# A change to a kernel

A Trainium2 kernel in raw Bass. Each change is traced through the code before it is run; then its result is given, and at the end why.

## The inputs

The reference program's inputs, by name, type and shape:

~~~text
x: float32 [1, 4096, 512]
ctx_1024: float32 [1, 3202, 512]
itok_BxS2_4_31999: int32 [1, 3202]
ctxb_2048x64: float32 [1, 3202, 64]
L0_xattn_A: float32 [64, 64]
L0_xattn_Bmat: float32 [512, 64]
L0_xattn_Cmat: float32 [64, 512]
L0_xattn_W_in: float32 [512, 512]
L0_xattn_b_in: float32 [512]
L0_xattn_W_qkv: float32 [1536, 512]
L0_xattn_b_qkv: float32 [1536]
L0_xattn_W_o: float32 [512, 512]
L0_xattn_b_o: float32 [512]
L0_xattn_W_prog: float32 [512, 64]
L0_xattn_b_prog: float32 [512]
L0_xattn_g1: float32 [512]
L0_xattn_beta1: float32 [512]
L0_xattn_g2: float32 [512]
L0_xattn_beta2: float32 [512]
~~~

## The kernel

This version passes the check below. Parts that the changes do not touch are left out, as marked.

~~~python
from contextlib import ExitStack
import concourse.bass as bass
from concourse import mybir
F32 = mybir.dt.float32
F32R = mybir.dt.float32r
I32 = mybir.dt.int32
ALU = mybir.AluOpType
ACT = mybir.ActivationFunctionType
AX_X = mybir.AxisListType.X
P = 128
T = 4096
KEYS = 3202
NT = -(-KEYS // P)
KPAD = NT * P
H = 512
FC = H // P
NH = 8
HD = H // NH
SD = 64
EPS = 1e-5
SCALE = HD ** -0.5
GT = 2
GW = GT * P
X_G = T // GW
C_G = KPAD // GW
NG = X_G + C_G
X_SLOTS = 8
OG_SLOTS = 3
LN_SLOTS = 4
QB = 512
QT = QB // P
PAIRS = NH // 2
# ... lines 33 to 53 stand in the diff
    return u > 0 and t % 2 == 1
def tiles_added(u):
    return NJ * max(u - 1, 0)
# ... lines 57 to 63 left out
def ctx_maxima(g):
    if g < 2:
        return []
    if g == C_G - 1:
        return [(0, m) for m in range(21, NM)]
    third = [(1, g - 3)] if 3 <= g < C_G - 2 else [(0, 20)] if g == C_G - 2 else []
# ... lines 70 to 76 stand in the diff
def projected(n):
    return 4 * (n + 1) if n < X_G else 4 * X_G + 6 * (n + 1 - X_G)
def x_slot(n):
# ... lines 80 to 84 left out
def unit(w):
    return w % BLOCKS, PAIR_ORDER[w // BLOCKS]
# ... lines 87 to 96 left out
def b_sum(u, t):
    return 16 * (len(B_TILES) * u + B_TILES.index(t) + 1)
def build(nc, x, ctx, ctxb, w_qkv_t, w_o_t, w_in, bmat, w_prog_t, a_t, cmat, cols, bo_rows, b_prog, out):
    es = ExitStack()
    with es:
        base = -(-nc.sbuf_base // 32) * 32
        es.enter_context(nc.sbuf_tensor("arena", [P, 53200], F32))
        def at(name, shape, offset, dt=F32):
            return nc.alloc_sbuf_tensor_at(name, shape, dt, offset=base + 4 * offset)
        def sem(name):
# ... lines 107 to 112 stand in the diff
        VV = PAIRS * 2 * KPAD
        RR = VV + NT * H
        kk = at("kk", [P, PAIRS, 2, KPAD], 0, F32R)
        v = at("v", [P, NT, H], VV)
        w3 = at("w3", [P, 3, FC, H], VV)
        win_sb = at("win_sb", [P, FC, H], VV + 12 * H)
        b_sb = at("b_sb", [P, FC, SD], VV + 16 * H)
        x_slots = [at("xs0", [P, GT, H], RR + 10240)] \
            + [at(f"xs{i}", [P, GT, H], VV + (18 + 2 * i) * H) for i in (1, 2, 3)] \
            + [at(f"xs{i}", [P, GT, H], (i + 2) * KPAD - 1280) for i in (4, 5)] \
# ... lines 123 to 127 left out
        def wq(lo):
            return kk[:, 0, lo, 0:FC * H].rearrange("p (c n) -> p c n", c=FC)
# ... lines 130 to 133 left out
        qh = [at("qh0", [P, QB], RR + 11264, F32R)] + [at(f"qh{i}", [P, QB], RR + QB * (i - 1), F32R) for i in (1, 2)]
        ql = [at(f"ql{i}", [P, QB], RR + 1024 + QB * i, F32R) for i in (0, 1)]
        sh = [at(f"sh{i}", [P, QB], RR + 2048 + QB * i, F32R) for i in (0, 1)]
        pt = [at(f"pt{i}", [P, 2 * QB], RR + 3072 + 2 * QB * i) for i in range(4)] \
# ... lines 138 to 145 stand in the diff
        acca = [at("acca0", [P, 2 * QB], RR + 9216), at("acca1", [P, 2 * QB], 3072)]
        ost = at("ost", [P, 2, QB], RR + 10240, F32R)
        mx_row = at("mx_row", [P, 2, QT], RR + 11776)
        mx_part = [at("mx_part0", [P, QT, 2, 7], RR + 12032), at("mx_part1", [P, QT, 2, 7], RR + 11784)]
        shift_row = at("shift_row", [2 * QT, P], RR + 11840, F32R)
        qx = at("qx", [P, QB], RR + 12096, F32R)
        oraw = at("oraw", [P, QB], RR + 12096)
        lnb = at("lnb", [P, 64], RR + 11968)
# ... lines 154 to 162 left out
        ones = at("ones", [P, HD], RR + 12864)
        w_u = at("w_u", [P, FC, SD], RR + 12928)
        col = at("col", [P, 8, FC], RR + 13184)
        small = at("small", [P, 48], RR + 13216)
        stats = small[:, 0:12].rearrange("p (t s) -> p t s", t=GT)
        mv = small[:, 12:16].rearrange("p (t s) -> p t s", t=GT)
        ve = small[:, 16:18]
        yi = small[:, 18:20].bitcast(I32)
        ya = at("ya", [P, LN_SLOTS, GT], RR + 11776)
# ... lines 172 to 178 stand in the diff
        og = at("og", [P, OG_SLOTS, 2, FC, GW], 6656, F32R)
        xb = at("xb", [P, 2, GT, H], 16896)
        bo = at("bo", [P, H], 18944)
        bvb = at("bvb", [P, FC, P], 19456)
        x1_first = at("x1_first", [P, 10 * GT, H], 19968)
        x1_last = at("x1_last", [P, 6 * GT, H], 0)
# ... lines 185 to 219 left out
        ps = es.enter_context(nc.psum_tensor("ps", [P, 8, 512], F32))
        cols_loaded = sem("cols_loaded"); w_loaded = [sem("wq_loaded"), sem("wk_loaded"), sem("wv_loaded")]
        win_loaded = sem("win_loaded")
        consts = sem("consts"); ones_set = sem("ones_set")
        bias_mm = sem("bias_mm"); bias_ready = sem("bias_ready")
        wu_mm = sem("wu_mm"); wu_raw = sem("wu_raw"); cu_mm = sem("cu_mm"); wu_ready = sem("wu_ready")
        wq_hi = sem("wq_hi"); wq_lo = sem("wq_lo"); w_scaled = sem("w_scaled"); wkv_hi = sem("wkv_hi"); wkv_lo = sem("wkv_lo")
        xs_loaded = [sem(f"xs_loaded_{i}") for i in range(X_SLOTS)]
        ln_step = sem("ln_step"); ln_ready = sem("ln_ready"); normed = sem("normed"); turned = sem("turned")
        n_hi = sem("n_hi"); n_ready = sem("n_ready"); proj_done = sem("proj_done")
        q_hi = sem("q_hi"); q_ready = sem("q_ready"); q_stored = [sem("q_stored_0"), sem("q_stored_1")]
        k_stored = sem("k_stored"); k_loaded = sem("k_loaded")
# ... lines 232 to 238 stand in the diff
        den_taken = sem("den_taken"); den8_loaded = sem("den8_loaded"); rden_ready = sem("rden_ready")
        rden_stored = sem("rden_stored"); rdenb_loaded = sem("rdenb_loaded"); o_taken = sem("o_taken"); o_scaled = sem("o_scaled")
        o_hi = sem("o_hi"); o_lo = sem("o_lo"); o_stored = sem("o_stored")
        wo_loaded = sem("wo_loaded"); bo_loaded = sem("bo_loaded"); wo_hi = sem("wo_hi"); wo_lo = sem("wo_lo")
        bvb_ready = sem("bvb_ready"); bo_mm = sem("bo_mm"); bo_ready = sem("bo_ready")
        og_loaded = [sem(f"og_loaded_{i}") for i in range(OG_SLOTS)]; x2_loaded = [sem("x2_loaded_0"), sem("x2_loaded_1")]
        xb_ready = sem("xb_ready"); y_done = sem("y_done"); x1_ready = sem("x1_ready")
        ln2_ready = sem("ln2_ready"); normed2 = sem("normed2"); n2_turned = sem("n2_turned"); n2t_ready = sem("n2t_ready")
        u_done = sem("u_done"); u_ready = sem("u_ready")
        mod_loaded = sem("mod_loaded"); cb_summed = sem("cb_summed"); mean_mm = sem("mean_mm"); mean_ready = sem("mean_ready")
        mod_mm = sem("mod_mm"); mod_ready = sem("mod_ready")
        c_cleared = sem("c_cleared"); c_hi = sem("c_hi"); c_ready = sem("c_ready")
        z_done = sem("z_done"); silu_done = sem("silu_done"); st_ready = sem("st_ready")
        u_low_ready = sem("u_low_ready"); v_cleared = sem("v_cleared"); v_started = sem("v_started"); seq_set = sem("seq_set"); seq_hi = sem("seq_hi"); seq_lo = sem("seq_lo"); cmp_step = sem("cmp_step"); sums_done = sem("sums_done"); flag_ready = sem("flag_ready"); tick = sem("tick")
        seq_z = sem("seq_z"); seq_silu = sem("seq_silu"); seq_st = sem("seq_st")
        s_hi = sem("s_hi"); s_lo = sem("s_lo"); f_done = sem("f_done"); f_added = sem("f_added"); stored = sem("stored")
# ... lines 255 to 260 left out
        def _(sp):
            def load_xs(n):
                wait(sp, turned, 2 * (x_before(n) + 1))
                src = x.rearrange("(g t p) f -> g p t f", p=P, t=GT)[n] if n < X_G \
                    else ctx.rearrange("(g t p) f -> g p t f", p=P, t=GT)[n - X_G]
                sp.dma_start(xs(n)[:, :, :], src).then_inc(xs_loaded[x_slot(n)], 16)
# ... lines 267 to 278 left out
            def store_k(g):
                for p in (0, 1):
                    sp.wait_ge(k_ready, FC * g + PAIR_ORDER.index(p) + 1)
                    keys = slice(g * GW, (g + 1) * GW)
                    sp.dma_start(k_scratch[p][:, :, keys], kk[:, p, :, keys].bitcast(F32)).then_inc(k_stored, 16)
            def send_shift(w):
                sp.wait_ge(shift_ready, w + 1)
                wait(sp, sh_loaded, 16 * (w - 1))
                wait(sp, shb_loaded, 16 * (w - 2))
                sp.dma_start(m_scratch[w % 2].rearrange("h (q k) -> (h q) k", k=P), shift_row[:, :].bitcast(F32)).then_inc(sh_stored, 16)
                sp.wait_ge(sh_stored, 16 * (w + 1))
                sp.dma_start(sh[w % 2][0:HD + 1:HD, :].bitcast(F32), m_scratch[w % 2]).then_inc(sh_loaded, 16)
            def spread_shift(w):
                wait(sp, shifted, tiles_added(w - 1))
                sp.dma_start(shb[w % 2][:, :, :], m_scratch[w % 2:w % 2 + 1].to_broadcast([P, 2, QB])).then_inc(shb_loaded, 16)
# ... lines 294 to 303 stand in the diff
                for h in (0, 1):
                    sp.dma_start(rdenb[HD * h:HD * (h + 1), :], r_scratch[u % 2, h:h + 1].to_broadcast([HD, QB]))\
                        .then_inc(rdenb_loaded, 16)
            def load_k(pi, part):
                sp.wait_ge(k_stored, 32 * C_G)
# ... lines 309 to 324 left out
            for n in range(X_SLOTS, NG):
# ... lines 326 to 328 left out
                if n == X_SLOTS + X_G + 1:
# ... lines 330 to 333 left out
                    sp.dma_start(qx[:, :].bitcast(F32), q_scratch[b, 0, p]).then_inc(qx_loaded, 16)
                if n - X_SLOTS - 1 >= X_G:
                    store_k(n - X_SLOTS - 1 - X_G)
            for g in range(NG - X_SLOTS - 1 - X_G, C_G - 1):
                store_k(g)
            sp.wait_ge(proj_done, projected(NG - 1) - 2)
            load_ql(0)
            for w in (1, 2):
                load_qh(w)
# ... lines 343 to 348 stand in the diff
                sp.dma_start(o_scratch[b].rearrange("l c p k -> c p l k")[p], ost[:, :, :].bitcast(F32)).then_inc(o_stored, 16)
            def load_og(d):
                for lo in (0, 1):
                    src = o_scratch[d // 2, lo].rearrange("c p k -> p c k")[:, :, (d % 2) * GW:(d % 2 + 1) * GW]
                    sp.dma_start(og[:, d % OG_SLOTS, lo].bitcast(F32), src).then_inc(og_loaded[d % OG_SLOTS], 16)
# ... lines 354 to 356 left out
            sp.wait_ge(k_stored, 32 * C_G)
            for u in range(UNITS):
                wait(sp, scored, NT * u)
# ... lines 360 to 371 left out
                if u == UNITS - 1:
                    sp.wait_ge(o_stored, 16 * (UNITS - BLOCKS + 1))
                    sp.wait_ge(shifted, tiles_added(UNITS - 1))
# ... lines 375 to 380 stand in the diff
                    send_shift(u + 1)
                    spread_shift(u + 1)
                if u > 0:
                    store_o(u - 1)
                if u == UNITS - 1:
                    sp.wait_ge(bo_mm, 1)
# ... lines 387 to 392 stand in the diff
                        sp.wait_ge(o_stored, 16 * (UNITS - BLOCKS + d // 2 + 1))
                    load_og(d)
# ... lines 395 to 415 left out
        def _(pool):
            nc.gpsimd.memset(ident[:, :], 0.0).then_inc(consts, 1)
            pool.wait_ge(consts, 1)
# ... lines 419 to 428 stand in the diff
            for w in (1, 2):
                pool.wait_ge(bias_mm, w + 1)
# ... lines 431 to 441 left out
            def add_tile(u, t):
                n, acc = NT * u + t, accp[u % 2]
                pool.wait_ge(exped, n + 1)
                if t == 0:
                    wait(pool, added_a[u % 2], 16 * (len(A_TILES) + 1) * (u // 2))
                    nc.gpsimd.tensor_copy(acc[:, :], pt[n % PT_SLOTS][:, :]).then_inc(added_p, 1)
                else:
                    pool.wait_ge(added_p, p_sum(u, t) - 1)
                    nc.gpsimd.tensor_tensor(acc[:, :], acc[:, :], pt[n % PT_SLOTS][:, :], ALU.add).then_inc(added_p, 1)
            def send_a(u, t):
                n, acc = NT * u + t, acca[u % 2]
                pool.wait_ge(exped, n + 1)
                if t == A_TILES[0]:
                    wait(pool, sum_spread, u - 1)
                    nc.gpsimd.dma_start(acc[:, :], pt[n % PT_SLOTS][:, :]).then_inc(added_a[u % 2], 16)
                else:
                    pool.wait_ge(added_a[u % 2], a_sum(u, t) - 16)
                    nc.gpsimd.dma_start(acc[:, :], pt[n % PT_SLOTS][:, :], accum_op=ALU.add).then_inc(added_a[u % 2], 16)
            def send_b(u, t):
                n = NT * u + t
                pool.wait_ge(exped, n + 1)
                if t == B_TILES[0]:
                    wait(pool, added_p, P_SUMS * u)
                    nc.gpsimd.dma_start(accb[:, :], pt[n % PT_SLOTS][:, :]).then_inc(added_b, 16)
                else:
                    pool.wait_ge(added_b, b_sum(u, t) - 16)
                    nc.gpsimd.dma_start(accb[:, :], pt[n % PT_SLOTS][:, :], accum_op=ALU.add).then_inc(added_b, 16)
            def add_b(u):
                acc = accp[u % 2]
                pool.wait_ge(added_b, 16 * len(B_TILES) * (u + 1))
                pool.wait_ge(added_p, P_SUMS * (u + 1) - 1)
                nc.gpsimd.tensor_tensor(acc[:, :], acc[:, :], accb[:, :], ALU.add).then_inc(added_p, 1)
            def send_sum(u):
# ... lines 475 to 483 stand in the diff
                nc.gpsimd.tensor_tensor(ost[:, 1], oraw[:, :], ost[:, 0].bitcast(F32), ALU.subtract).then_inc(o_lo, 1)
            def add_bias(d):
                pool.wait_ge(x2_loaded[d % 2], 16 * (d // 2 + 1))
                for t in range(GT):
                    ins = nc.gpsimd.tensor_tensor(xb[:, d % 2, t], xb[:, d % 2, t], bo[:, :], ALU.add)
                ins.then_inc(xb_ready, 1)
            for u in range(UNITS):
                for t in range(NT):
                    if t in A_TILES:
# ... lines 493 to 500 stand in the diff
                        low_o(u - 1)
                    if t == 23 and u == UNITS - 1:
                        pool.wait_ge(bo_ready, 1)
                        for d in (0, 1):
                            add_bias(d)
                add_b(u)
# ... lines 507 to 512 stand in the diff
                    low_o(UNITS - 1)
            for d in range(X_G):
# ... lines 515 to 518 left out
        def _(act):
            def norm(n):
                act.wait_ge(ln_ready, n + 1)
                for t in range(GT):
                    ins = nc.scalar.activation(xs(n)[:, t], xs(n)[:, t], ACT.Identity,
                                               bias=nmr1[:, n // 2 % 2, n % 2 * GT + t:n % 2 * GT + t + 1],
                                               scale=ya1[:, n // 2 % 2, n % 2 * GT + t:n % 2 * GT + t + 1])
# ... lines 526 to 533 left out
            def high_q(n, chunks):
                wait(act, q_stored[n % 2], 32 * (n // 2))
                if n == 0:
                    act.wait_ge(bias_ready, 1)
                for c in chunks:
                    act.wait_ge(proj_done, projected(n - 1) + (c + 1))
                    nc.scalar.activation(q_stage(n % 2, 0)[:, c], ps[:, 2 + c, 0:GW], ACT.Identity,
                                         bias=bqkv[:, 0, c:c + 1]).then_inc(q_hi, 1)
            def take_v(g, t):
                act.wait_ge(proj_done, projected(X_G + g - 1) + ((1, 4)[t] if g < C_G - 1 else (5, 6)[t]))
                nc.scalar.activation(v[:, GT * g + t], ps[:, 7, :], ACT.Copy).then_inc(v_ready, 1)
            def high_k(g, i):
                c = PAIR_ORDER[i]
                act.wait_ge(proj_done, projected(X_G + g - 1) + ((2, 3, 5, 6)[i] if g < C_G - 1 else i + 1))
                nc.scalar.activation(kk[:, c, 0, g * GW:(g + 1) * GW], ps[:, 2 + i % 3, 0:GW], ACT.Identity,
                                     bias=bqkv[:, 1, c:c + 1]).then_inc(k_hi, 1)
            def shift(w):
                act.wait_ge(max_turned, w + 1)
                wait(act, sh_stored, 16 * w)
                nc.scalar.activation(shift_row[:, :], ps[0:2 * QT, turn_bank(w), 0:P], ACT.Copy, scale=-1.0)\
                    .then_inc(shift_ready, 1)
            act.wait_ge(cols_loaded, 16)
            act.wait_ge(w_loaded[0], 16)
            for c in range(FC):
                nc.scalar.activation(wq(0)[:, c], w3[:, 0, c], ACT.Identity, scale=g1[:, c:c + 1]).then_inc(wq_hi, 1)
# ... lines 559 to 561 left out
            for n in range(NG):
# ... lines 563 to 568 left out
                if n < X_G:
                    high_q(n, range(2 if n == 0 else 0, FC))
                    if 5 <= n < 13:
                        w, c = divmod(n - 5, FC)
                        act.wait_ge(w_scaled, n - 4)
                        nc.scalar.activation(wkv[:, w, 0, c], w3[:, w + 1, c], ACT.Copy).then_inc(wkv_hi, 1)
# ... lines 575 to 588 left out
            for i in range(FC):
                high_k(C_G - 1, i)
            shift(0)
            for t in range(GT):
                take_v(C_G - 1, t)
            def exp_tile(u, t):
                n = NT * u + t
                if added(u, t):
                    act.wait_ge(shifted, tiles_added(u) + t // 2 + 1)
# ... lines 598 to 606 stand in the diff
                    else:
                        act.wait_ge(added_p, p_sum(v_, t_))
                elif n >= 4:
                    act.wait_ge(k_stored, 32 * C_G)
# ... lines 611 to 627 stand in the diff
                wait(act, o_stored, 16 * u)
                nc.scalar.activation(ost[:, 0], oraw[:, :], ACT.Copy).then_inc(o_hi, 1)
            for u in range(UNITS):
                for j in range(NJ):
                    exp_tile(u, 2 * j)
                    exp_tile(u, 2 * j + 1)
# ... lines 634 to 639 stand in the diff
                    if j == TURN_STEP and u + 1 < UNITS:
                        shift(u + 1)
                    if u == UNITS - 2 and j in (3, 5, 7, 9):
                        c = (j - 3) // 2
                        act.wait_ge(wo_loaded, 16)
                        nc.scalar.activation(wo_hl[:, 0, c], wo_raw[:, c], ACT.Copy).then_inc(wo_hi, 1)
            take_o(UNITS - 1)
            def norm2(d):
                act.wait_ge(ln2_ready, d + 1)
                wait(act, n2_turned, 2 * (d - 1))
                for t in range(GT):
                    ins = nc.scalar.activation(xn[:, d % 2, t], x1(d)[:, t], ACT.Identity,
                                               bias=nmr[:, d % LN_SLOTS, t:t + 1], scale=ya[:, d % LN_SLOTS, t:t + 1])
                ins.then_inc(normed2, 1)
            def take_n2(d):
                wait(act, u_done, d // 2)
# ... lines 656 to 659 left out
            def take_u(i):
# ... lines 661 to 667 left out
                for a in (0, 1):
                    d = 2 * i + a
                    ins = nc.scalar.activation(u_high[SD:2 * SD, d * GW:(d + 1) * GW], ps[SD * a:SD * (a + 1), 6, 0:GW],
                                               ACT.Identity, bias=cu[a])
                ins.then_inc(u_ready, 1)
            norm2(0)
            for d in range(X_G):
                if d + 1 < X_G:
                    norm2(d + 1)
                if d > 0 and d % 2 == 0:
                    take_u(d // 2 - 1)
# ... lines 679 to 684 stand in the diff
                    act.wait_ge(v_cleared, 1)
                    nc.scalar.activation(v_steps[:, SCAN_FROM, :], v_steps[:, 0, :], ACT.Silu).then_inc(v_started, 1)
                if d == 13:
                    act.wait_ge(mod_ready, 1)
                    act.wait_ge(c_cleared, 1)
                    for rows in (slice(0, SD), slice(SD, 2 * SD)):
                        nc.scalar.activation(c1[rows, :], c_aug[0:SD, :], ACT.Copy)
                    nc.scalar.activation(c2[SD:SD + 1, :], c_aug[SD:SD + 1, :], ACT.Copy).then_inc(c_hi, 1)
# ... lines 693 to 704 left out
            def high_s(d):
                src = s_all[0:SD, d * GW:(d + 1) * GW]
# ... lines 707 to 713 left out
            with act.If(good == 0):
                nc.scalar.activation(su_seq[0:SD, :], u_high[SD:2 * SD, :], ACT.Copy).then_inc(seq_set, 1)
# ... lines 716 to 726 left out
        def _(dve):
# ... lines 728 to 751 left out
            def norm_scale(first, last):
                a, b = first % 2 * GT, last % 2 * GT + GT
                wait(dve, normed, first // 2 * 2 - 2)
# ... lines 755 to 782 left out
            def low_k(g, i):
                c = PAIR_ORDER[i]
                dve.wait_ge(k_hi, FC * g + (i + 1))
                nc.vector.scalar_tensor_tensor(out=kk[:, c, 1, g * GW:(g + 1) * GW], in0=ps[:, 2 + i % 3, 0:GW],
                                               scalar=bqkv[:, 1, c:c + 1],
                                               in1=kk[:, c, 0, g * GW:(g + 1) * GW].bitcast(F32),
                                               op0=ALU.add, op1=ALU.subtract).then_inc(k_ready, 1)
            def take_max(w, m):
                if m == 0:
                    wait(dve, max_ready, w - 1)
# ... lines 793 to 797 left out
                else:
                    a = 2 * (m - (NM - 2))
                    nc.vector.tensor_reduce(mx_part[w % 2][:, a:a + 2, :, 6].rearrange("p q h -> p h q"),
                                            ps[:, b:b + 2, 0:2 * TAIL_N].rearrange("p h (q k) -> p h q k", q=2),
                                            AX_X, ALU.max).then_inc(max_taken, 1)
            def row_max(w):
                dve.wait_ge(max_taken, NM * (w + 1) if w else M_EARLY)
                wait(dve, max_turned, w)
# ... lines 806 to 818 left out
            nc.vector.tensor_tensor(bqkv[:, 0], ps[:, 7, 0:FC], bq, ALU.add).then_inc(bias_ready, 1)
# ... lines 820 to 822 left out
            for n in range(NG):
# ... lines 824 to 833 left out
                if n < X_G:
# ... lines 835 to 846 left out
                    if n == 5:
                        dve.wait_ge(bias_mm, 3)
                        nc.vector.tensor_tensor(bqkv[:, 1:3], ps[:, 7, FC:3 * FC].rearrange("p (w c) -> p w c", w=2),
                                                col[:, 5:7, :], ALU.add).then_inc(bias_ready, 1)
# ... lines 851 to 860 left out
            for i in range(FC):
                take_max(*ctx_maxima(C_G - 1)[i])
                low_k(C_G - 1, i)
            take_max(*ctx_maxima(C_G - 1)[FC])
            row_max(0)
            def add_shift(u, t):
                b = 2 * (t % 2)
                if t == 1:
                    dve.wait_ge(shb_loaded, 16 * u)
                dve.wait_ge(scored, NT * u + t)
# ... lines 871 to 879 stand in the diff
                    .then_inc(wo_lo, 1)
            for u in range(UNITS):
                for j in range(NJ):
                    todo = maxima_of(u, j)
                    for w, m in todo[:1]:
                        take_max(w, m)
                    if added(u, 2 * j + 1):
# ... lines 887 to 893 stand in the diff
                    if u == UNITS - 1 and j < 3:
                        low_wo(j)
                    if u == UNITS - 1 and j == 4:
                        nc.vector.tensor_copy(bvb[:, :, :], bqkv[:, 2, :].rearrange("p (c o) -> p c o", o=1)
                                              .to_broadcast([P, FC, P])).then_inc(bvb_ready, 1)
                    if u == UNITS - 1 and j == 5:
                        low_wo(3)
                    if u == UNITS - 1 and j == 8:
                        dve.wait_ge(bo_mm, 1)
                        dve.wait_ge(bo_loaded, 16)
                        nc.vector.tensor_tensor(bo[:, :], ps[:, 4, :], bo[:, :], ALU.add).then_inc(bo_ready, 1)
            def project(d):
# ... lines 906 to 911 left out
                wait(dve, normed2, d - LN_SLOTS + 1)
                layernorm(d % LN_SLOTS, lambda t: x1(d)[:, t, :], ln2_ready)
            for d in range(X_G):
# ... lines 915 to 917 left out
                if d == 11:
                    dve.wait_ge(o_scaled, UNITS)
# ... lines 920 to 931 left out
                if d == 14:
                    dve.wait_ge(mod_mm, 1)
                    nc.vector.tensor_tensor(c_aug[SD:SD + 1, :], ps[0:1, 7, :], bp[:, :], ALU.add).then_inc(mod_ready, 1)
# ... lines 935 to 941 left out
            nc.vector.tensor_tensor(ends, v_steps[:, LCH - 1, :], u_steps[:, LCH - 1, :], ALU.add).then_inc(cmp_step, 1)
# ... lines 943 to 945 left out
            for k in range(LCH):
# ... lines 947 to 949 left out
                nc.vector.tensor_tensor(s_steps[:, k, :], v_steps[:, k, :], u_steps[:, k, :], ALU.add).then_inc(st_ready, 1)
# ... lines 951 to 953 left out
            nc.vector.tensor_reduce(flag_f[:, 0:1], ps[0:1, 2, 0:NCH], AX_X, ALU.max).then_inc(cmp_step, 1)
# ... lines 955 to 958 left out
            with dve.If(good == 0):
# ... lines 960 to 962 left out
                nc.vector.tensor_tensor(s_all[0:SD, :], v_seq, u_high[SD:2 * SD, :], ALU.add).then_inc(seq_st, 1)
# ... lines 964 to 968 left out
            for d in range(X_G):
                for t in range(GT):
                    dve.wait_ge(f_done, GT * d + (t + 1))
                    nc.vector.tensor_tensor(x1(d)[:, t, :], ps[:, 4 + 2 * (d % 2) + t, :],
                                            x1(d)[:, t, :], ALU.add).then_inc(f_added, 1)
        @block.tensor
        def _(pe):
            mm = nc.tensor.matmul
            PASSES = [(k, a, b) for k in range(FC) for a, b in ((0, 0), (0, 1), (1, 0))]
            def turn(n):
                pe.wait_ge(normed, n + 1)
                wait(pe, n_ready, 2 * n)
# ... lines 981 to 986 left out
            def bias(w, columns):
# ... lines 988 to 994 left out
            def project_q(n, chunks):
                pe.wait_ge(n_ready, 2 * (n + 1))
                for c in chunks:
                    wait(pe, q_ready, FC * (n - 1) + (c + 1))
# ... lines 999 to 1002 left out
            def project_v(n, t):
                g = n - X_G
                wait(pe, v_ready, GT * g + t)
# ... lines 1006 to 1009 left out
            def project_k(n, i):
# ... lines 1011 to 1013 left out
                wait(pe, k_ready, FC * g + 1 if i == 3 else FC * (g - 1) + (4, 2, 3)[i])
                for j, (k, a, b) in enumerate(PASSES):
                    ins = mm(ps[:, 2 + i % 3, 0:GW], wkv[:, 0, a, k, c * P:(c + 1) * P], n_part(n % 2, b)[:, k],
                             start=(j == 0), stop=(j == len(PASSES) - 1))
                ins.then_inc(proj_done, 1)
            def maxima(w, m):
# ... lines 1020 to 1026 stand in the diff
                p, q = k_slot(w), qx if (w, m) in EARLY and w else qh[w % 3]
                for h in (0, 1):
                    r = slice(HD * h, HD * (h + 1))
                    bank = max_bank(w, m) + h
                    if m < NM - 2:
                        a = QB * (m // QT)
                        ins = mm(ps[:, bank, :], q[r, (m % QT) * P:(m % QT + 1) * P], kk[r, p, 0, a:a + QB],
# ... lines 1034 to 1040 left out
            def early_maxima(pairs):
                for w, m in pairs:
                    pe.wait_ge(k_ready, FC * (C_G - 1 if m >= NM - 2 else 2 * (m // QT) + 1) + 1)
                    maxima(w, m)
            def turn_max(w):
                pe.wait_ge(max_ready, w + 1)
                wait(pe, den_taken, w - 1)
                if w == 0:
                    pe.wait_ge(n_ready, 2 * NG)
                nc.tensor.transpose(ps[0:2 * QT, turn_bank(w), 0:P], mx_row[:, :, :].rearrange("p h q -> p (h q)"), ident[:, :])\
                    .then_inc(max_turned, 1)
# ... lines 1052 to 1111 left out
            pe.wait_ge(k_ready, FC * C_G)
            pe.wait_ge(v_ready, GT * C_G)
            pe.wait_ge(shift_ready, 1)
            pe.wait_ge(ones_set, 2)
            rows = (slice(0, HD), slice(HD, 2 * HD))
            def open_tile(u, t):
# ... lines 1118 to 1120 left out
                wait(pe, exped, NT * u + t - 1)
            def shift_scores(u, t, first):
                if t == 0:
                    pe.wait_ge(sh_loaded, 16 * (u + 1))
# ... lines 1125 to 1138 left out
            def score_tile(u, t):
                open_tile(u, t)
                shift_scores(u, t, True)
# ... lines 1142 to 1154 stand in the diff
                if u + 1 < UNITS:
                    pe.wait_ge(shift_ready, u + 2)
                for i in range(4):
                    ins = mm(ps[32 * i:32 * (i + 1), 7, 0:QB // 2], ones[:, 0:32],
                             acca[u % 2][:, i * QB // 2:(i + 1) * QB // 2], start=True, stop=True)
                ins.then_inc(sum_spread, 1)
            def bias_o():
                pe.wait_ge(bvb_ready, 1)
                pe.wait_ge(wo_loaded, 16)
                pe.wait_ge(max_taken, NM * UNITS)
# ... lines 1165 to 1205 left out
            def project(d, t):
                pe.wait_ge(og_loaded[d % OG_SLOTS], 32 * (d // OG_SLOTS + 1))
                wait(pe, x1_ready, GT * (d - 1) + (t + 1))
# ... lines 1209 to 1213 left out
            def turn2(d):
                pe.wait_ge(normed2, d + 1)
                wait(pe, n2t_ready, 2 * d)
# ... lines 1217 to 1222 left out
            def finish(i):
                pe.wait_ge(n2t_ready, 4 * (i + 1))
                wait(pe, u_ready, i)
                if i == 0:
                    pe.wait_ge(o_taken, UNITS)
                for k in range(FC):
                    for a in (0, 1):
# ... lines 1230 to 1235 stand in the diff
                project(d, 0)
                project(d, 1)
            for d in range(X_G):
# ... lines 1239 to 1258 left out
            for k in range(SCAN_FROM, SCAN_TO):
                for h, c in scan_halves():
                    wait(pe, silu_done, 2 * (k - 1 - SCAN_FROM) + (h + 1))
# ... lines 1262 to 1280 left out
            for d in range(X_G):
                pe.wait_ge(s_lo, d + 1)
                for t in range(GT):
                    wait(pe, f_added, GT * (d - 2) + (t + 1))
# ... lines 1285 to 1322 left out
~~~

## The check

Each version is built for the chip and then run in the instruction-level simulator with its race detector on. The run must end, and the outputs must be finite and agree with the reference within bounds. A version can fail by a data race, a semaphore race, a deadlock, NaN or inf, wrong values, a read of memory that it has not written, or a refusal by the build. The simulator fills memory that was never written with NaN and refuses most reads of bytes that still belong to an earlier tile.

## Change 1, to the kernel above

~~~diff
--- before.py
+++ after.py
@@ -33,21 +33,22 @@
 BLOCKS = T // QB
 UNITS = BLOCKS * PAIRS
 NJ = NT // 2
-PAD_SCORE = -2.0 ** 100
 TAIL = 6 * QB
 TAIL_N = KEYS - TAIL
 NM = 6 * QT + 2
 M_LEAD = 4
 M_EARLY = NM + 2 * M_LEAD
+M_ORDER = [*range(2 * M_LEAD), NM - 2, NM - 1, *range(2 * M_LEAD, NM - 2)]
 def maxima_of(u, j):
     first = M_EARLY + 2 * (NJ * u + j)
-    return [(i // NM, i % NM) for i in range(first, min(first + 2, NM * UNITS))]
+    return [(i // NM, M_ORDER[i % NM]) for i in range(first, min(first + 2, NM * UNITS))]
 TURN_STEP = NJ - M_LEAD
 PAIR_ORDER = [2, 3, 0, 1]
 K_PARTS = 4
 A_TILES = [1, 5, 9, 13, 17, 21, 24]
 B_TILES = [3, 7, 11, 15, 19]
-P_TILES = [t for t in range(NT) if t not in A_TILES + B_TILES]
+P_TILES = [t for t in range(NT - 1) if t not in A_TILES + B_TILES]
+TAIL_KEYS = KEYS - (NT - 1) * P
 P_SUMS = len(P_TILES) + 1
 PT_SLOTS = 6
 def added(u, t):
@@ -70,7 +71,7 @@
     return [(0, 2 * (g - 2)), (0, 2 * (g - 2) + 1)] + third
 EARLY = [p for g in range(C_G) for p in ctx_maxima(g)]
 def nth_max(w, m):
-    return EARLY.index((w, m)) if (w, m) in EARLY else NM * w + m
+    return EARLY.index((w, m)) if (w, m) in EARLY else NM * w + M_ORDER.index(m)
 def wait(eng, sem, value):
     if value > 0:
         eng.wait_ge(sem, value)
@@ -107,6 +108,8 @@
             return es.enter_context(nc.semaphore(name))
         q_scratch = nc.dram_tensor("q_scratch", [BLOCKS, 2, PAIRS, P, QB], F32).ap()
         k_scratch = nc.dram_tensor("k_scratch", [2, P, 2, KPAD], F32).ap()
+        t_scratch = nc.dram_tensor("t_scratch", [2, TAIL_KEYS, 2 * QB], F32).ap()
+        v_scratch = nc.dram_tensor("v_scratch", [TAIL_KEYS, H], F32).ap()
         m_scratch = nc.dram_tensor("m_scratch", [2, 2, QB], F32).ap()
         r_scratch = nc.dram_tensor("r_scratch", [2, 2, QB], F32).ap()
         o_scratch = nc.dram_tensor("o_scratch", [BLOCKS, 2, PAIRS, P, QB], F32).ap()
@@ -138,8 +141,10 @@
             + [at(f"pt{i}", [P, 2 * QB], 2 * QB * (i - 4)) for i in (4, 5)]
         accp = [at(f"accp{i}", [P, 2 * QB], RR + 7168 + 2 * QB * i) for i in (0, 1)]
         rdenb = at("rdenb", [P, QB], 2048)
-        den8 = at("den8", [P, 8], 2560)
-        rden8 = at("rden8", [P, 8], 2568)
+        tailb = at("tailb", [P, TAIL_KEYS, QB], 2048)
+        den8 = at("den8", [P, 1 + TAIL_KEYS, 8], RR + 11968)
+        rden8 = at("rden8", [P, 8], RR + 11992)
+        v_tail = at("v_tail", [P, PAIRS, TAIL_KEYS], RR + 12000)
         den_sb = at("den_sb", [P, QB], 6144)
         shb = [at("shb0", [P, 2, QB], 8704), at("shb1", [P, 2, QB], 4096)]
         accb = at("accb", [P, 2 * QB], 5120)
@@ -172,7 +177,6 @@
         yb = small[:, 24:26]
         nmr = at("nmr", [P, LN_SLOTS, GT], RR + 11784)
         cu = [small[0:SD, 30:31], small[SD:2 * SD, 30:31]]
-        pad = small[:, 31:32]
         bqkv = small[:, 32:44].rearrange("p (w c) -> p w c", w=3)
         wo_raw = at("wo_raw", [P, FC, H], 10752)
         wo_hl = at("wo_hl", [P, 2, FC, H], 12800, F32R)
@@ -232,7 +236,9 @@
         v_ready = sem("v_ready"); k_hi = sem("k_hi"); k_ready = sem("k_ready")
         qh_loaded = [sem(f"qh_loaded_{i}") for i in range(3)]; ql_loaded = [sem(f"ql_loaded_{i}") for i in range(2)]
         max_done = sem("max_done"); max_taken = sem("max_taken"); max_ready = sem("max_ready")
-        max_turned = sem("max_turned"); shift_ready = sem("shift_ready"); qx_loaded = sem("qx_loaded"); sh_loaded = sem("sh_loaded")
+        max_turned = sem("max_turned"); shift_ready = sem("shift_ready"); qx_loaded = sem("qx_loaded"); v_tail_stored = sem("v_tail_stored"); v_tail_loaded = sem("v_tail_loaded")
+        tail_stored = sem("tail_stored"); tail_loaded = sem("tail_loaded"); tail_scaled = sem("tail_scaled"); tail_added = sem("tail_added")
+        den_summed = sem("den_summed"); sh_loaded = sem("sh_loaded")
         scored = sem("scored"); sh_stored = sem("sh_stored"); shb_loaded = sem("shb_loaded")
         shifted = sem("shifted"); exped = sem("exped"); pv_done = sem("pv_done")
         added_a = [sem("added_a_0"), sem("added_a_1")]; added_b = sem("added_b"); added_p = sem("added_p"); sum_spread = sem("sum_spread")
@@ -294,10 +300,25 @@
             def fold_den(u):
                 sp.wait_ge(den_taken, u + 1)
                 for i in range(4):
-                    sp.dma_start(den8[32 * i:32 * (i + 1), :],
+                    sp.dma_start(den8[32 * i:32 * (i + 1), 0, :],
                                  den_sb[32 * i:32 * i + 1, 0:QB // 2].rearrange("o (p j) -> o p j", j=8)).then_inc(den8_loaded, 16)
+            def send_tail(u):
+                n = NT * u + NT - 1
+                sp.wait_ge(exped, n + 1)
+                wait(sp, tail_loaded, 32 * (u - 1))
+                wait(sp, den8_loaded, 80 * u)
+                sp.dma_start(t_scratch[u % 2], pt[n % PT_SLOTS][0:TAIL_KEYS, :]).then_inc(tail_stored, 16)
+                sp.wait_ge(tail_stored, 16 * (u + 1))
+                wait(sp, o_scaled, u)
+                for h in (0, 1):
+                    sp.dma_start(tailb[HD * h:HD * (h + 1), :, :],
+                                 t_scratch[u % 2:u % 2 + 1, :, h * QB:(h + 1) * QB].to_broadcast([HD, TAIL_KEYS, QB]))\
+                        .then_inc(tail_loaded, 16)
+                wait(sp, rden_ready, u)
+                sp.dma_start(den8[:, 1:1 + TAIL_KEYS, :], t_scratch[u % 2].rearrange("k (p j) -> p k j", j=8)).then_inc(den8_loaded, 16)
             def spread_rden(u):
                 sp.wait_ge(rden_ready, u + 1)
+                sp.wait_ge(tail_added, TAIL_KEYS * (u + 1))
                 sp.dma_start(r_scratch[u % 2].rearrange("h (p j) -> (h p) j", j=8), rden8[:, :]).then_inc(rden_stored, 16)
                 sp.wait_ge(rden_stored, 16 * (u + 1))
                 wait(sp, o_scaled, u)
@@ -343,6 +364,12 @@
             store_k(C_G - 1)
             sp.wait_ge(ones_set, 3)
             send_shift(0)
+            sp.wait_ge(v_ready, GT * C_G)
+            sp.dma_start(v_scratch, v[0:TAIL_KEYS, NT - 1, :]).then_inc(v_tail_stored, 16)
+            sp.wait_ge(v_tail_stored, 16)
+            for k in range(TAIL_KEYS):
+                for p in range(PAIRS):
+                    sp.dma_start(v_tail[:, p, k:k + 1], v_scratch[k, p * P:(p + 1) * P].rearrange("(p o) -> p o", o=1)).then_inc(v_tail_loaded, 16)
             def store_o(u):
                 b, p = unit(u)
                 sp.wait_ge(o_lo, u + 1)
@@ -375,6 +402,7 @@
                     for d in (0, 1):
                         load_og(d)
                 if u > 0:
+                    send_tail(u - 1)
                     fold_den(u - 1)
                     spread_rden(u - 1)
                 if u + 1 < UNITS:
@@ -387,6 +415,8 @@
                     sp.wait_ge(wo_lo, FC)
                     load_og(2)
             for d in range(2, X_G):
+                if d == 4:
+                    send_tail(UNITS - 1)
                 if d >= OG_SLOTS:
                     sp.wait_ge(y_done, GT * (d - OG_SLOTS + 1))
                     if d % 2 == 0:
@@ -419,10 +449,8 @@
             nc.gpsimd.affine_select(out=ident[:, :], in_=ident[:, :], compare_op=ALU.not_equal, fill=1.0,
                                     base=0, pattern=[[-1, P]], channel_multiplier=1).then_inc(consts, 1)
             nc.gpsimd.memset(ones[:, :], 1.0)
-            nc.gpsimd.memset(pad[:, :], PAD_SCORE)
             nc.gpsimd.memset(ones_row[:, :].bitcast(F32), 0.0).then_inc(ones_set, 1)
             pool.wait_ge(ones_set, 1)
-            nc.gpsimd.memset(pad[0:KEYS - (NT - 1) * P, :], 0.0)
             nc.gpsimd.memset(ones_row[0:1, :].bitcast(F32), 1.0)
             nc.gpsimd.memset(ones_row[HD:HD + 1, :].bitcast(F32), 1.0).then_inc(ones_set, 1)
             pool.wait_ge(ones_set, 2)
@@ -475,9 +503,15 @@
                 pool.wait_ge(added_p, P_SUMS * (u + 1))
                 pool.wait_ge(added_a[u % 2], a_sum(u, A_TILES[-1]))
                 nc.gpsimd.dma_start(acca[u % 2][:, :], accp[u % 2][:, :], accum_op=ALU.add).then_inc(added_a[u % 2], 16)
+            def add_tail(u):
+                pool.wait_ge(tail_scaled, u + 1)
+                pool.wait_ge(o_taken, u + 1)
+                for k in range(TAIL_KEYS):
+                    wait(pool, tail_added, TAIL_KEYS * u + k)
+                    nc.gpsimd.tensor_tensor(oraw[:, :], oraw[:, :], tailb[:, k, :], ALU.add).then_inc(tail_added, 1)
             def scale_o(u):
                 pool.wait_ge(rdenb_loaded, 32 * (u + 1))
-                pool.wait_ge(o_taken, u + 1)
+                pool.wait_ge(tail_added, TAIL_KEYS * (u + 1))
                 nc.gpsimd.tensor_tensor(oraw[:, :], oraw[:, :], rdenb[:, :], ALU.mult).then_inc(o_scaled, 1)
             def low_o(u):
                 pool.wait_ge(o_hi, u + 1)
@@ -493,8 +527,10 @@
                         send_a(u, t)
                     elif t in B_TILES:
                         send_b(u, t)
-                    else:
+                    elif t in P_TILES:
                         add_tile(u, t)
+                    if t == 10 and u > 0:
+                        add_tail(u - 1)
                     if t == 18 and u > 0:
                         scale_o(u - 1)
                     if t == 22 and u > 0:
@@ -507,6 +543,8 @@
                 send_sum(u)
             for d in range(2, X_G):
                 add_bias(d)
+                if d == 8:
+                    add_tail(UNITS - 1)
                 if d == 10:
                     scale_o(UNITS - 1)
                 if d == 12:
@@ -598,9 +636,12 @@
                 else:
                     act.wait_ge(scored, n + 2 if added(u, t + 1) else n + 1)
                 if n >= PT_SLOTS:
-                    act.wait_ge(pv_done, n - PT_SLOTS + 1)
                     v_, t_ = divmod(n - PT_SLOTS, NT)
-                    if t_ in A_TILES:
+                    if t_ < NT - 1:
+                        act.wait_ge(pv_done, (NT - 1) * v_ + t_ + 1)
+                    if t_ == NT - 1:
+                        act.wait_ge(tail_stored, 16 * (v_ + 1))
+                    elif t_ in A_TILES:
                         act.wait_ge(added_a[v_ % 2], a_sum(v_, t_))
                     elif t_ in B_TILES:
                         act.wait_ge(added_b, b_sum(v_, t_))
@@ -611,17 +652,25 @@
                 b = 2 * (t % 2)
                 src = ps[:, b:b + 2, :].rearrange("p a k -> p (a k)")
                 if t == NT - 1:
-                    nc.scalar.activation(pt[n % PT_SLOTS][:, :], src, ACT.Exp, bias=pad[:, 0:1], scale=SCALE)\
+                    nc.scalar.activation(pt[n % PT_SLOTS][0:TAIL_KEYS, :], src[0:TAIL_KEYS, :], ACT.Exp, scale=SCALE)\
                         .then_inc(exped, 1)
                 else:
                     nc.scalar.activation(pt[n % PT_SLOTS][:, :], src, ACT.Exp, scale=SCALE).then_inc(exped, 1)
             def take_o(u):
-                act.wait_ge(pv_done, NT * (u + 1))
+                act.wait_ge(pv_done, (NT - 1) * (u + 1))
                 wait(act, o_lo, u)
                 nc.scalar.activation(oraw[:, :], ps[:, 6, :], ACT.Copy).then_inc(o_taken, 1)
+            def scale_tail(u):
+                p = unit(u)[1]
+                if u == 0:
+                    act.wait_ge(v_tail_loaded, 16 * PAIRS * TAIL_KEYS)
+                act.wait_ge(tail_loaded, 32 * (u + 1))
+                for k in range(TAIL_KEYS):
+                    ins = nc.scalar.activation(tailb[:, k, :], tailb[:, k, :], ACT.Copy, scale=v_tail[:, p, k:k + 1])
+                ins.then_inc(tail_scaled, 1)
             def take_den(u):
                 act.wait_ge(sum_spread, u + 1)
-                wait(act, den8_loaded, 64 * u)
+                wait(act, den8_loaded, 80 * u)
                 nc.scalar.activation(den_sb[0:97, 0:QB // 2], ps[0:97, 7, 0:QB // 2], ACT.Copy).then_inc(den_taken, 1)
             def high_o(u):
                 act.wait_ge(o_scaled, u + 1)
@@ -634,6 +683,7 @@
                     if j == 0 and u > 0:
                         take_o(u - 1)
                     if j == 4 and u > 0:
+                        scale_tail(u - 1)
                         take_den(u - 1)
                     if j == 10 and u > 0:
                         high_o(u - 1)
@@ -679,6 +729,8 @@
                 take_n2(d)
                 if d == 0:
                     take_den(UNITS - 1)
+                if d == 4:
+                    scale_tail(UNITS - 1)
                 if d == 6:
                     high_o(UNITS - 1)
                 if d == 12:
@@ -871,9 +923,11 @@
                 nc.vector.tensor_tensor(ps[:, b:b + 2, :], ps[:, b:b + 2, :], shb[u % 2][:, :, :], ALU.add)\
                     .then_inc(shifted, 1)
             def invert(u):
-                dve.wait_ge(den8_loaded, 64 * (u + 1))
+                dve.wait_ge(den8_loaded, 80 * (u + 1))
                 wait(dve, rden_stored, 16 * u)
-                nc.vector.reciprocal(rden8[:, :], den8[:, :]).then_inc(rden_ready, 1)
+                nc.vector.tensor_reduce(rden8[:, :], den8[:, :, :].rearrange("p k j -> p j k"), AX_X, ALU.add).then_inc(den_summed, 1)
+                dve.wait_ge(den_summed, u + 1)
+                nc.vector.reciprocal(rden8[:, :], rden8[:, :]).then_inc(rden_ready, 1)
             def low_wo(c):
                 dve.wait_ge(wo_hi, c + 1)
                 nc.vector.tensor_tensor(wo_hl[:, 1, c], wo_raw[:, c], wo_hl[:, 0, c].bitcast(F32), ALU.subtract)\
@@ -887,7 +941,7 @@
                         add_shift(u, 2 * j + 1)
                     for w, m in todo[1:]:
                         take_max(w, m)
-                        if m == NM - 1:
+                        if m == M_ORDER[-1]:
                             row_max(w)
                     if u > 0 and j == 6:
                         invert(u - 1)
@@ -1020,7 +1074,7 @@
                 wait(pe, max_taken, nth_max(w, m))
                 if m == 0 and w == 1:
                     pe.wait_ge(qx_loaded, 16)
-                elif m == 0 or (w, m) == (1, 2 * M_LEAD):
+                elif m == 0 or (w, m) == (1, M_ORDER[2 * M_LEAD]):
                     pe.wait_ge(qh_loaded[w % 3], 16 * (w // 3 + 1))
                 if m == 0 and w % BLOCKS == 0 and w // BLOCKS >= 2:
                     pe.wait_ge(k_loaded, 16 * K_PARTS * (w // BLOCKS - 1))
@@ -1142,13 +1196,15 @@
                 scores(u, t, False, True)
             def pv(u, t):
                 n, p = NT * u + t, unit(u)[1]
+                if t == NT - 1:
+                    return
                 if t == 0:
                     wait(pe, o_taken, u)
                 pe.wait_ge(exped, n + 1)
                 for h in (0, 1):
                     f = P * p + HD * h
                     ins = mm(ps[HD * h:HD * (h + 1), 6, :], v[:, t, f:f + HD], pt[n % PT_SLOTS][:, h * QB:(h + 1) * QB],
-                             start=(t == 0), stop=(t == NT - 1))
+                             start=(t == 0), stop=(t == NT - 2))
                 ins.then_inc(pv_done, 1)
             def spread_sum(u):
                 pe.wait_ge(added_a[u % 2], 16 * (len(A_TILES) + 1) * (u // 2 + 1))
@@ -1230,6 +1286,7 @@
                         ins = mm(ps[SD * a:SD * (a + 1), 6, 0:GW], w_u[:, k, :], nt[:, a, k],
                                  start=(k == 0), stop=(k == FC - 1))
                 ins.then_inc(u_done, 1)
+            pe.wait_ge(exped, NT * UNITS)
             pe.wait_ge(wo_lo, FC)
             pe.wait_ge(bo_ready, 1)
             for d in range(OG_SLOTS):
~~~

### Trace

1. Hunks in order.
- Constants: PAD_SCORE goes; M_ORDER reorders the maxima; P_TILES drops tile 25; TAIL_KEYS = 3202 - 25*128 = 2.
- nth_max uses M_ORDER.index.
- DRAM: t_scratch [2,2,1024] and v_scratch [2,512].
- SBUF: tailb at 2048; den8 [P,3,8], rden8 and v_tail at RR+11968, 11992, 12000; pad removed.
- Seven semaphores added.
- SP: send_tail, v_tail loads, an extra wait in spread_rden, calls at each unit and at d == 4.
- Pool: pad memsets removed; add_tail added at t == 10 and d == 8; scale_o waits on tail_added.
- ACT: slot waits rewritten, exp of tile 25 on two rows, take_o count, scale_tail, den8_loaded 80.
- DVE: invert reduces, then inverts; row_max trigger.
- PE: qh wait, pv skips tile 25, final exped wait.

2. Maxima order. M_ORDER = 0..7, 24, 25, 8..23. EARLY holds (0,0..25) and (1,0..7): 26 + 8 = 34 = M_EARLY. The first late index, i = 34, gives (1, M_ORDER[8]) = (1,24), and nth_max gives 26 + 8 = 34. The late wait for qh is on `(1, M_ORDER[2 * M_LEAD])`, the same pair. The last of a unit is 23, where `m == M_ORDER[-1]` calls row_max. Position parity equals m parity throughout. max_bank's body is left out.

3. Key split. The tail keys are partitions 0 and 1 of tile 25. Exp writes pt rows 0:2 only, so the padding bias is not needed. Sums: 25 tiles less 7 A and 5 B leave 13 P tiles, P_SUMS 14; add_b waits 14(u+1) - 1. Pool's chain now reads `elif t in P_TILES`, so tile 25 never enters it. The group on bank 6 opens at t = 0 and stops at t = 24; take_o waits 25(u+1), which is what 25 pv increments a unit make.

4. pt slot reuse. Does exp of tile n+6 still wait for every reader? For t_ < 25 it waits pv_done 25v_ + t_ + 1 plus the matching sum. For t_ = 25 (tile 5 of the next unit) the only reader is the DMA to t_scratch, and `act.wait_ge(tail_stored, 16 * (v_ + 1))` covers it. Rows 2:128 of that slot were last read for tile 19, whose readers tile 25's own exp waited for. Closed.

5. Can tile 5 of unit u hang on SP? At u SP waits scored 26u, then send_tail(u-1): exped 26u, then the store. Before that, the last wait of SP's iteration u-1 is in store_o(u-2), met near t = 22 of unit u-1. After the store, o_scaled u-1 and rden_ready u-1 come from work inside unit u-1. No visible wait there needs tile 5 of unit u. The loads in lines 360 to 371 are left out.

6. Middle unit chain. send_tail(u-1) loads tailb; ACT at j == 4 scales it, then take_den; SP folds; DVE at j == 6 inverts after 80u; Pool at t == 10 adds twice; SP's spread_rden sees rden_ready u and tail_added 2u; Pool at t == 18 scales. Each wait points to an instruction earlier on its queue than anything waiting on it, so no cycle shows.

7. Overlap of tailb (2048..3072) with rdenb (2048..2560). The rdenb load waits `tail_added, TAIL_KEYS * (u + 1)`, hence after Pool's last read of tailb and, through tail_scaled, ACT's writes. The next tailb load waits o_scaled u, after Pool's read of rdenb. acca1 starts at 3072. At the end x1(12) covers 2048..3072, and DVE at d == 11 waits o_scaled 32, which follows the last add_tail. Before unit 0 these bytes are kk of pair 0, released by `sp.wait_ge(k_stored, 32 * C_G)`.

8. Counts met by mixed DMA increments. den8_loaded: 16 + 64 per unit. send_tail(u) waits 80u before adding its 16, so take_den's 80u cannot be reached by unit u's load in place of a fold. tail_loaded 32(u-1): loads for u-1 were issued only after o_scaled u-1, which follows scale_tail(u-2) seeing 32(u-1). t_scratch's other reader, the den8 load, is covered by 80u. The Trainium skill's DMA page says that only the full count means the data has landed; these waits use full totals.

9. den8 layout. t_scratch column p*8 + j goes to den8[p, k, j]; den_sb strip i goes to partitions 32i.., column 256i + 8q + j = 8(32i + q) + j. These match. All three planes are written before 80(u+1). The reduce view [P,8,3] over X gives [P,8]; den_summed orders the reciprocal behind the reduce, the wait that the skill's VectorE page asks for. The rden_stored wait guards rden8.

10. Bytes at RR+11968..12008 lie in lnb (11968..12032), below mx_part0 at 12032. SP writes v_tail after v_ready 26, which ACT raises behind all its norms; DVE's lnb work precedes ln_ready. Other names over these bytes in lines 154 to 219 are not printed.

11. v_tail values. Row r of bank 6 for pair p is feature 128p + r; the DMA takes v_scratch[k, 128p:128p+128] onto partitions. tailb rows 64h.. take columns 512h... The product is the missing PV term before normalising, and add_tail precedes scale_o. The scale operand [P,1] is one the skill's ScalarE page allows; whether the builder objects to Copy with it is not shown by the printed lines. All operands of Pool are SBUF.

12. PSUM. Without pv(u,25) PE no longer waits exped of that tile there. open_tile waits exped n-1 before reusing a score bank, and `pe.wait_ge(exped, NT * UNITS)` guards project. Bank 6 is guarded by o_taken.

13. Last unit. n = 831, slot 3, at RR+6144. SP reads it at d == 4 after y_done 2 (d = 3); ACT scales at d = 4 after take_den at d = 0; Pool adds at d = 8 and scales at d = 10; ACT is held at d == 6 until then, as already in the old order. New question: spread_rden(31) now holds SP until Pool has passed add_bias(8), which needs x2 of d = 8. If SP issued that load behind the spread, the kernel would hang. The place of fold, spread and x2 loads is in lines 395 to 415, left out. Phase-two buffers over slot 3 (lines 185 to 219) are likewise unseen.

14. Weighing: no printed line shows a fault. The riskiest new access is the tailb load over rdenb's bytes, closed by `wait(sp, o_scaled, u)` and its counterpart tail_added wait. The remaining doubt is a hang in the final phase, resting on unseen lines. The forecast is a pass.

Verdict before the run: it passes the check (chance of passing: 66 in 100).

### Result

The version passed the check. It also gave the right result on a Trainium2 chip.

## Why change 1 passed

A near version failed with a data race:

~~~text
PsumBankConflict: PSUM bank conflict (core 0): PE WRITE(ps) and the earlier Activation READ(ps) both use PSUM bank 2, partitions 0-31, and nothing orders them: the earlier instruction is Activation instruction #1293 and engine PE is only synchronized with Activation instructions through #1292.
Prior Instruction I-8934 : ACT Activation wait:S[added_b]>=2560 out=[dt.float32@pt3_74_set:[[1024, 2], [1, 1024]]] in=[dt.float32@ps_set+1024:[[4096, 2], [1, 1024]], 0, 0.125, 0] func=ActivationFunctionType.Exp  update:S[exped]++1
[cut]
~~~

From that version to this one:

~~~diff
--- before.py
+++ after.py
@@ -1287,4 +1287,5 @@
                                  start=(k == 0), stop=(k == FC - 1))
                 ins.then_inc(u_done, 1)
+            pe.wait_ge(exped, NT * UNITS)
             pe.wait_ge(wo_lo, FC)
             pe.wait_ge(bo_ready, 1)
~~~

The change drops the last `pv` of each unit (`if t == NT - 1:` then `return`), and with it that tile's `pe.wait_ge(exped, n + 1)`. That was PE's own wait for the exp of tile 25, which reads PSUM banks 2 and 3 (`b = 2 * (t % 2)`).

Between units the order survives. Tile 1 of the next unit reuses banks 2 and 3, and `open_tile` waits `NT * u + t - 1`, there 26u, which includes tile 25 of the unit before. After unit 31 no next unit exists. `spread_sum` follows sums that end with tile 24. `pe.wait_ge(exped, NT * UNITS)`, that is 832, restores the order before `project`.

The near version lacks only this line. Its message names an ACT exp reading `ps_set+1024` (bank 2) on two partitions into `pt3`, waiting `added_b` 2560. That is n = 831: slot 831 % 6 = 3, and `b_sum(31, 19)` = 16 * 160 = 2560. PE was synchronized through #1292, not this #1293. The PE write is unnamed, likely `project`, whose body is left out.

The rule comes from the message and the PSUM page of the Trainium skill: two engines on one bank and quadrant must be ordered.

The trace in hindsight. The forecast was right. Step 12 decided it: it names the lost wait in `pv` and the two lines that replace it, `open_tile` inside the run and the `exped` wait before `project`. Step 14 ranked the `tailb` load as riskiest; the near version shows that the tail of the PE queue was as sharp an edge.

Steps 2, 5, 7, 10 and 13 leaned on left-out lines. The pass settles for the simulator, and the separate chip run's right result supports, the hang doubted in step 13, the bytes over slot 3, and the names over RR+11968 to 12008. The build accepted `ACT.Copy` with a [P,1] scale, the doubt of step 11.

To carry over. When a change removes a consumer instruction, list the waits it carried, and check the last iteration separately: the next iteration's wait that covers them elsewhere does not exist there, so the first PSUM write of the next phase to the same bank and quadrant needs its own wait, unless its engine is already ordered behind the earlier access.
